# A change to a kernel

A Trainium2 kernel in Tile for eight cores. Each change is traced through the code before it is run; then its result is given, and at the end why.

## The inputs

From the reference program:

~~~python
kernel_name = 'mk_seq_postln_d1_jaxref_r8_7fd003'
~~~

The reference program's inputs, by name, type and shape, before any split over the cores:

~~~text
L0_attn_x: bfloat16 [8, 256, 128]
L0_ffn_wqkv: bfloat16 [2, 128, 1536]
L0_ffn_q_scale: bfloat16 [2, 64]
L0_ffn_k_scale: bfloat16 [2, 64]
L0_ffn_wo: bfloat16 [2, 512, 128]
L0_ffn_ln_g: bfloat16 [2, 128]
L0_ffn_ln_b: bfloat16 [2, 128]
L0_ffn_w1: bfloat16 [2, 128, 682]
L0_ffn_b1: bfloat16 [2, 682]
L0_ffn_w2: bfloat16 [2, 341, 128]
L0_ffn_b2: bfloat16 [2, 128]
~~~

## The kernel

This version passes the check below.

~~~python
import math
from contextlib import ExitStack
import ml_dtypes
import numpy as np
import concourse.bass as bass
from concourse import mybir
F32 = mybir.dt.float32
BF = mybir.dt.bfloat16
ALU = mybir.AluOpType
ACT = mybir.ActivationFunctionType
AX = mybir.AxisListType
NEG = -1.0e30
LN_EPS = 1e-5
SS_SCALE = float(2.0**20)
R_BACK = float(2.0**10)
R_CLIP = 1e12 / R_BACK
LN_EXP_SET = "natural_log_exp_and_others"
GELU_SET = "gelu_and_others"
CT1 = 136
def input_shard_spec():
    return {"L0_attn_x": (("core_a", "core_b", "hbm"), None, None)}
def _consts():
    p = np.arange(128)
    ident = np.eye(128, dtype=np.float32)
    m0 = np.where((p[None, :] <= p[:, None]) & (p[:, None] - p[None, :] <= 64), 0.0, NEG)
    m1 = np.full((128, 128), NEG)
    for q in range(64):
        for c in range(64):
            if c <= q:
                m1[q, c] = 0.0
                m1[64 + q, 64 + c] = 0.0
            if c >= q:
                m1[q, 64 + c] = 0.0
                m1[64 + q, c] = 0.0
    cen = ident - 1.0 / 128.0
    ones_mean = np.full((128, 128), 1.0 / 128.0)
    mask4 = np.zeros((128, 4))
    mask4[p, (p // 8) % 4] = 1.0
    ind = np.zeros((128, 2))
    ind[:64, 0] = 1.0
    ind[64:, 1] = 1.0
    one = np.ones((128, 2))
    itop, ibot = ident.copy(), ident.copy()
    itop[64:] = 0.0
    ibot[:64] = 0.0
    pack = [ident, mask4, ind, one, m0, m0.T, m1, m1.T, cen, ones_mean, itop, ibot]
    names = ["ident", "mask4", "ind", "one", "m0", "mt0", "m1", "mt1", "cen", "mean", "itop", "ibot"]
    offs, o = {}, 0
    for n, a in zip(names, pack):
        offs[n] = (o, a.shape[1])
        o += a.shape[1]
    arr = np.concatenate(pack, axis=1).astype(ml_dtypes.bfloat16)
    n = 256
    dh = 64
    half = np.arange(0, dh, 2, dtype=np.float64)
    inv = 1.0 / 10000.0 ** (half / dh)
    t = np.arange(n, dtype=np.float64)
    fr = t[:, None] * inv[None, :]
    base = (half + 0.4 * dh) / (1.4 * dh)
    sc = base[None, :] ** ((t - n // 2) / 32.0)[:, None]
    cos, sin = np.cos(fr), np.sin(fr)
    tab = np.zeros((2, 128, 2, 2, 64))
    for s, f in ((0, sc * 8.0), (1, 1.0 / sc)):
        f = f * R_BACK
        c2 = np.concatenate([cos * f, cos * f], axis=1)
        s2 = np.concatenate([sin * f, -sin * f], axis=1)
        tab[:, :, 0, s, :] = c2.reshape(2, 128, 64)
        tab[:, :, 1, s, :] = s2.reshape(2, 128, 64)
    tab = tab.transpose(1, 0, 2, 3, 4).reshape(128, 512).astype(np.float32)
    return arr, offs, tab
def kernel(tc, ins, outs):
    nc = tc.nc
    E = mybir.EngineType
    with ExitStack() as st:
        sb = st.enter_context(tc.tile_pool(name="sb", bufs=1))
        wk = st.enter_context(tc.tile_pool(name="wk", bufs=2))
        ps = st.enter_context(tc.tile_pool(name="ps", bufs=8, space=bass.MemoryType.PSUM))
        st.enter_context(tc.manual_schedule(engines={E.PE, E.Activation, E.DVE, E.Pool, E.SP}))
        _body(tc, nc, sb, wk, ps, ins, outs)
def _body(tc, nc, sb, wk, ps, ins, outs):
    x_in = ins["L0_attn_x"]
    wqkv_in, wo_in = ins["L0_ffn_wqkv"], ins["L0_ffn_wo"]
    w1_in, w2_in = ins["L0_ffn_w1"], ins["L0_ffn_w2"]
    carr, offs, tabarr = _consts()
    cdram = nc.inline_tensor(carr, name="consts_bf")
    tdram = nc.inline_tensor(tabarr, name="rope_tab")
    def bank(shape, dt=F32):
        return ps.tile(shape, dt, name="bank")
    V, S, G, T = nc.vector, nc.scalar, nc.gpsimd, nc.tensor
    mm = T.matmul
    acc = dict(start=False, stop=True, skip_group_check=True)
    ct1 = sb.tile([128, CT1], BF, name="ct1")
    ct2 = sb.tile([128, carr.shape[1] - CT1], BF, name="ct2")
    xt = sb.tile([128, 2, 128], BF, name="xt")
    nc.scalar.dma_start(out=ct1[:], in_=cdram[:, 0:CT1])
    nc.sync.dma_start(out=xt[:], in_=x_in[0].rearrange("(p two) d -> p two d", two=2))
    S.preload_act_table_set(LN_EXP_SET)
    def C(n):
        o, w = offs[n]
        return ct1[:, o : o + w] if o < CT1 else ct2[:, o - CT1 : o - CT1 + w]
    ident = C("ident")
    W, WO, W1, W2 = [], [], [], []
    for l in range(2):
        W.append(sb.tile([128, 3, 8, 64], BF, name=f"wqkv{l}"))
        WO.append(sb.tile([128, 4, 128], BF, name=f"wo{l}"))
        W1.append(sb.tile([128, 2, 384], BF, name=f"w1_{l}"))
        W2.append(sb.tile([128, 3, 128], BF, name=f"w2_{l}"))
    tabf = sb.tile([128, 512], F32, name="tabf")
    qsk = sb.tile([128, 2, 2, 64], BF, name="qsk")
    lnr = sb.tile([4, 128], BF, name="lnr")
    b1r = sb.tile([1, 2, 2, 384], BF, name="b1r")
    b2r = sb.tile([2, 2, 128], BF, name="b2r")
    b2f = sb.tile([1, 128], BF, name="b2f")
    onesz = sb.tile([2, 257], BF, name="onesz")
    xv = sb.tile([128, 16, 9], BF, name="xv")
    H = [sb.tile([128, 257], BF, name=f"h{l}") for l in range(2)]
    OT = [sb.tile([128, 4, 257], BF, name=f"ot{l}") for l in range(2)]
    U = [sb.tile([128, 3, 257], BF, name=f"u{l}") for l in range(2)]
    epst = sb.tile([128, 1], F32, name="epst")
    V.memset(epst[:], LN_EPS)
    mhalf = sb.tile([128, 1], F32, name="mhalf")
    V.memset(mhalf[:], -0.5)
    G.memset(xv[:], 1.0)
    G.memset(onesz[:], 1.0)
    G.memset(onesz[:, 0:1], 0.0)
    G.memset(onesz[0:1, 0:1], 1.0)
    G.memset(b2r[:], 0.0)
    G.memset(H[0][:, 0:1], 0.0)
    G.memset(H[0][0:64, 256:257], 0.0)
    G.memset(b1r[:, :, :, 341:384], 0.0)
    for l in range(2):
        G.memset(W1[l][:, :, 341:384], 0.0)
        G.memset(W2[l][:, 2, :], 0.0)
        G.memset(OT[l][:, :, 0:1], 0.0)
        G.memset(U[l][:, :, 0:1], 0.0)
    nc.sync.dma_start(out=tabf[:], in_=tdram[:, :])
    for s, nm in ((0, "L0_ffn_q_scale"), (1, "L0_ffn_k_scale")):
        nc.sync.dma_start(out=qsk[:, :, s, :], in_=ins[nm][:, :].unsqueeze(0).to_broadcast([128, 2, 64]))
    nc.sync.dma_start(out=W[0][:].rearrange("p s h d -> p (s h d)"), in_=wqkv_in[0])
    nc.sync.dma_start(out=ct2[:], in_=cdram[:, CT1:])
    for l in range(2):
        if l:
            nc.sync.dma_start(out=W[l][:].rearrange("p s h d -> p (s h d)"), in_=wqkv_in[l])
        for g in range(2):
            nc.sync.dma_start(
                out=WO[l][64 * g : 64 * g + 64, :, :],
                in_=wo_in[l, 256 * g : 256 * g + 256, :].rearrange("(i d) m -> d i m", d=64),
            )
        nc.sync.dma_start(out=W1[l][:, :, 0:341], in_=w1_in[l].rearrange("p (s c) -> p s c", s=2))
        if not l:
            nc.sync.dma_start(out=lnr[0:2, :], in_=ins["L0_ffn_ln_g"][:, :])
            nc.sync.dma_start(out=lnr[2:4, :], in_=ins["L0_ffn_ln_b"][:, :])
            nc.sync.dma_start(
                out=b1r[:, :, :, 0:341], in_=ins["L0_ffn_b1"][:, :].rearrange("l (s c) -> l s c", s=2).unsqueeze(0)
            )
            for f in range(2):
                fs = slice(64 * f, 64 * f + 64)
                nc.sync.dma_start(out=b2r[f : f + 1, :, fs], in_=ins["L0_ffn_b2"][:, fs].unsqueeze(0))
            nc.sync.dma_start(out=b2f[:], in_=ins["L0_ffn_b2"][1:2, :])
        nc.sync.dma_start(out=W2[l][:, 0:2, :], in_=w2_in[l, 0:256, :].rearrange("(c p) m -> p c m", p=128))
        nc.sync.dma_start(out=W2[l][0:85, 2, :], in_=w2_in[l, 256:341, :])
    def ln_tok(src_ap, out_ap, tag):
        stt = wk.tile([128, 6], F32, name="bst_" + tag)
        V.bn_stats(stt[:], src_ap)
        mv = wk.tile([128, 2], F32, name="bmv_" + tag)
        V.bn_aggr(mv[:], stt[:])
        r = wk.tile([128, 1], F32, name="rs_" + tag)
        if tag == "z":
            ve = wk.tile([128, 1], F32, name="ve_" + tag)
            G.tensor_tensor(ve[:], mv[:, 1:2], epst[:], op=ALU.add)
            G.tensor_tensor(r[:], ve[:], mhalf[:], op=ALU.pow)
        else:
            lv = wk.tile([128, 1], F32, name="lv_" + tag)
            S.activation(lv[:], mv[:, 1:2], ACT.Ln, bias=epst[:])
            S.activation(r[:], lv[:], ACT.Exp, scale=-0.5)
        V.tensor_scalar(out_ap, src_ap, mv[:, 0:1], r[:], op0=ALU.subtract, op1=ALU.mult)
    RS = [None, None]
    def prep_rs(l):
        rs = sb.tile([128, 8], F32, name=f"wors{l}")
        V.tensor_reduce(rs[:], WO[l][:].rearrange("p i (f m) -> p (i f) m", f=2), axis=AX.X, op=ALU.add)
        V.tensor_scalar(rs[:], rs[:], -1.0 / 128.0, None, op0=ALU.mult)
        RS[l] = rs
    x0 = sb.tile([128, 2, 128], BF, name="x0")
    xTs = sb.tile([128, 128], BF, name="xTs")
    xm4 = sb.tile([128, 4, 128], BF, name="xm4")
    pxT = [bank([128, 128]), bank([128, 128])]
    for b in pxT:
        mm(b[:], xt[:, 0, :], ident, start=True, stop=True)
    S.activation(xTs[:], pxT[0][:], ACT.Copy)
    V.tensor_tensor(
        xm4[:],
        pxT[1][:].unsqueeze(1).to_broadcast([128, 4, 128]),
        C("mask4").unsqueeze(2).to_broadcast([128, 4, 128]),
        op=ALU.mult,
    )
    S.activation(xv[:, :, 0:8], xt[:, 0, :].rearrange("p (h e) -> p h e", h=16), ACT.Copy)
    sc0 = 1.0 / math.sqrt(8.0)
    negm0 = sb.tile([128, 16], BF, name="negm0")
    P0 = sb.tile([128, 16, 64], BF, name="P0")
    sbk = []
    for rg in range(4):
        b = bank([128, 4, 64])
        sbk.append(b)
        r = slice(32 * rg, 32 * rg + 32)
        for sg in range(2):
            c = slice(64 * sg, 64 * sg + 64)
            mm(b[c, :, :], xTs[r, c], xm4[r, :, c], start=True, stop=True, tile_position=(32 * rg, 64 * sg))
    po = bank([128, 16, 9])
    for rg in range(4):
        V.tensor_reduce(negm0[:, 4 * rg : 4 * rg + 4], sbk[rg][:], axis=AX.X, op=ALU.max, negate=True)
    def s0_max(rg):
        for sg in range(2):
            c = slice(64 * sg, 64 * sg + 64)
            for j in range(4):
                k = 4 * rg + j
                mm(sbk[rg][c, j, :], negm0[c, k : k + 1].to_broadcast([64, 64]), ident[c, c], **acc)
        S.activation(P0[:, 4 * rg : 4 * rg + 4, :], sbk[rg][:], ACT.Exp, scale=sc0)
    def s0_pv(rg):
        for h in range(4 * rg, 4 * rg + 4):
            for sg in range(2):
                c = slice(64 * sg, 64 * sg + 64)
                mm(po[c, h, :], P0[c, h, :], xv[c, h, :], start=True, stop=True)
    s0_max(0)
    s0_max(1)
    for rg in range(4):
        if rg + 2 < 4:
            s0_max(rg + 2)
        s0_pv(rg)
    ln_tok(xt[:, 1, :], x0[:, 1, :], "a")
    prep_rs(0)
    rd0 = sb.tile([128, 16], F32, name="rd0")
    V.reciprocal(rd0[:], po[:, :, 8])
    a0 = sb.tile([128, 16, 8], F32, name="a0")
    V.tensor_tensor(a0[:], po[:, :, 0:8], rd0[:].unsqueeze(2).to_broadcast([128, 16, 8]), op=ALU.mult)
    r0 = sb.tile([128, 128], F32, name="r0")
    V.tensor_tensor(r0[:], a0[:].rearrange("p h e -> p (h e)"), xt[:, 0, :], op=ALU.add)
    ln_tok(r0[:], x0[:, 0, :], "b")
    pT0 = [bank([128, 2, 128]), bank([128, 2, 128])]
    for b in pT0:
        for par in (1, 0):
            mm(b[:, par, :], x0[:, par, :], ident, start=True, stop=True)
    pv = [b[:].rearrange("p r i -> p i r") for b in pT0]
    S.activation(H[0][0:64, 0:256].rearrange("p (i r) -> p i r", r=2), pv[0][0:64], ACT.Copy)
    V.tensor_copy(H[0][64:128, 1:257].rearrange("p (i r) -> p i r", r=2), pv[1][64:128])
    lnc = sb.tile([128, 4], F32, name="lnc")
    lbc = sb.tile([128, 2], BF, name="lbc")
    tab, WOC, B1C = [None] * 2, [None] * 2, [None] * 2
    def prep_tab(l):
        tb = sb.tile([128, 2, 2, 8, 64], BF, name=f"tab{l}")
        tab[l] = tb
        for t in range(2):
            for ab in range(2):
                o = 128 * (2 * t + ab)
                G.tensor_tensor(
                    tb[:, t, ab].rearrange("p (i s) d -> p i (s d)", s=2),
                    tabf[:, o : o + 128].unsqueeze(1).to_broadcast([128, 4, 128]),
                    qsk[:, l, :, :].rearrange("p s d -> p (s d)").unsqueeze(1).to_broadcast([128, 4, 128]),
                    op=ALU.mult,
                )
    def prep_ln():
        plc = bank([128, 4])
        mm(plc[:], lnr[:], ident[0:4, 0:4], start=True, stop=True)
        V.tensor_copy(lnc[:], plc[:])
        V.tensor_copy(lbc[:], plc[:, 2:4])
    def prep_wo(l):
        woc = sb.tile([128, 4, 2, 128], BF, name=f"woc{l}")
        rsv = RS[l][:].rearrange("p (i f) -> p i f", f=2)
        for f in range(2):
            same = slice(64 * f, 64 * f + 64)
            other = slice(64 - 64 * f, 128 - 64 * f)
            sbc = rsv[:, :, f : f + 1].to_broadcast([128, 4, 64])
            G.tensor_tensor(woc[:, :, f, same], WO[l][:, :, same], sbc, op=ALU.add)
            G.tensor_copy(woc[:, :, f, other], sbc)
        WOC[l] = woc
    def prep_bias(l):
        pb = bank([128, 6])
        for s in range(2):
            for c in range(3):
                k = 3 * s + c
                cs = slice(128 * c, 128 * c + 128)
                mm(pb[:, k : k + 1], b1r[0:1, l, s, cs], onesz[0:1, 1:2], start=(k == 0), stop=True, skip_group_check=True)
                mm(pb[:, k : k + 1], W1[l][:, s, cs], lbc[:, l : l + 1], **acc)
        b1c = sb.tile([128, 6], BF, name=f"b1c{l}")
        V.tensor_copy(b1c[:], pb[:])
        B1C[l] = b1c
    QK, VT = {}, {}
    def attention(l, t):
        Hl, Wl, tb = H[l], W[l], tab[l]
        c0 = 128 * t
        hT = Hl[:, c0 : c0 + 128]
        AB = wk.tile([128, 2, 4, 2, 2, 64], BF, name="AB")
        sqs, pqks = [], []
        for g in range(2):
            pqT = bank([128, 4, 128])
            for c in range(4):
                s, h = c % 2, 4 * g + 2 * (c // 2)
                mm(pqT[:, c, :], Wl[:, s, h : h + 2, :].rearrange("p h d -> p (h d)"), hT, start=True, stop=True)
            sq = wk.tile([128, 4, 128], BF, name=f"sq{g}")
            S.activation(sq[:], pqT[:], ACT.Square)
            sqs.append(sq)
        yield
        pss = bank([128, 16])
        for g in range(2):
            pqk = bank([128, 8, 64])
            mm(
                pqk[:].rearrange("p (h s) d -> p h s d", s=2),
                hT,
                Wl[:, 0:2, 4 * g : 4 * g + 4, :].rearrange("p s h d -> p h s d"),
                start=True,
                stop=True,
            )
            for c in range(4):
                k = 8 * g + 4 * (c // 2) + c % 2
                mm(pss[:, k : k + 3 : 2], sqs[g][:, c, :], C("ind"), start=True, stop=True)
            lns = wk.tile([128, 8], F32, name="lns")
            S.activation(lns[:], pss[:, 8 * g : 8 * g + 8], ACT.Ln, scale=SS_SCALE)
            rr = wk.tile([128, 8], F32, name="rr")
            S.activation(rr[:], lns[:], ACT.Exp, scale=-0.5)
            qn = wk.tile([128, 8, 64], BF, name="qn")
            V.scalar_tensor_tensor(
                qn[:], rr[:].unsqueeze(2).to_broadcast([128, 8, 64]), R_CLIP, pqk[:], op0=ALU.min, op1=ALU.mult
            )
            A = AB[:, 0, :, :, g, :].rearrange("p i s d -> p (i s) d")
            B = AB[:, 1, :, :, g, :].rearrange("p i s (f e) -> p (i s) f e", f=2)
            V.tensor_tensor(A, qn[:], tb[:, t, 0], op=ALU.mult)
            for f in range(2):
                es, eo = slice(32 * f, 32 * f + 32), 1 - f
                V.tensor_tensor(B[:, :, eo, :], qn[:, :, es], tb[:, t, 1, :, es], op=ALU.mult)
            yield
        pvv = bank([128, 512])
        mm(pvv[:], hT, Wl[:, 2, :, :], start=True, stop=True)
        v = wk.tile([128, 8, 64], BF, name=f"v{t}")
        S.activation(v[:].rearrange("p h d -> p (h d)"), pvv[:], ACT.Copy)
        VT[t] = v
        if t == 1:
            pvm = bank([128, 512])
            mm(pvm[0:64, :], Hl[:, 128:192], Wl[:, 2, :, :], start=True, stop=True)
            mm(pvm[64:128, :], Hl[:, 64:128], Wl[:, 2, :, :], start=True, stop=True)
            vm = wk.tile([128, 8, 64], BF, name="vmix")
            S.activation(vm[:].rearrange("p h d -> p (h d)"), pvm[:], ACT.Copy)
        yield
        qk = wk.tile([128, 4, 2, 128], BF, name=f"qk{t}")
        QK[t] = qk
        for hf in range(2):
            pr = bank([128, 2, 2, 128])
            for ii in range(2):
                i = 2 * hf + ii
                for s in range(2):
                    mm(pr[:, ii, s, :], AB[:, 0, i, s].rearrange("p g d -> p (g d)"), ident, start=True, stop=False)
                    mm(pr[:, ii, s, :], AB[:, 1, i, s].rearrange("p g d -> p (g d)"), ident, start=False, stop=True)
            S.activation(qk[:, 2 * hf : 2 * hf + 2, :, :], pr[:], ACT.Copy)
        yield
        k0 = QK[0]
        mS, mT = (C("m0"), C("mt0")) if t == 0 else (C("m1"), C("mt1"))
        negm = wk.tile([128, 8], BF, name="negm")
        pSs = []
        for g in range(2):
            pS = bank([128, 4, 128])
            mm(pS[:], ident, mS.unsqueeze(1).to_broadcast([128, 4, 128]), start=True, stop=True)
            pSs.append(pS)
        grs = [slice(0, 64), slice(64, 128)]
        for i in range(4):
            for g, gr in enumerate(grs):
                mm(pSs[g][:, i, 0:64], qk[gr, i, 0, :], qk[gr, i, 1, 0:64], **acc)
            for g, gr in enumerate(grs):
                if t == 1:
                    mm(pSs[g][0:64, i, 64:128], qk[gr, i, 0, 0:64], k0[gr, i, 1, 64:128], **acc)
                mm(pSs[g][64:128, i, 64:128], qk[gr, i, 0, 64:128], qk[gr, i, 1, 64:128], **acc)
        for g in range(2):
            pS = pSs[g]
            V.tensor_reduce(negm[:, 4 * g : 4 * g + 4], pS[:], axis=AX.X, op=ALU.max, negate=True)
        pSTs = []
        for g in range(2):
            pST = bank([128, 4, 128])
            mm(pST[:], ident, mT.unsqueeze(1).to_broadcast([128, 4, 128]), start=True, stop=True)
            pSTs.append(pST)
        for i in range(4):
            if t == 0:
                for g, gr in enumerate(grs):
                    mm(pSTs[g][0:64, i, :], qk[gr, i, 1, 0:64], qk[gr, i, 0, :], **acc)
                    mm(pSTs[g][64:128, i, 64:128], qk[gr, i, 1, 64:128], qk[gr, i, 0, 64:128], **acc)
            else:
                for g, gr in enumerate(grs):
                    mm(pSTs[g][0:64, i, :], qk[gr, i, 1, 0:64], qk[gr, i, 0, :], **acc)
                    mm(pSTs[g][64:128, i, 0:64], k0[gr, i, 1, 64:128], qk[gr, i, 0, 0:64], **acc)
                for g, gr in enumerate(grs):
                    mm(pSTs[g][64:128, i, 64:128], qk[gr, i, 1, 64:128], qk[gr, i, 0, 64:128], **acc)
        yield
        PT = []
        for g in range(2):
            for i in range(4):
                k = 4 * g + i
                mm(pSTs[g][:, i, :], negm[:, k : k + 1].to_broadcast([128, 128]), ident, **acc)
            pt = wk.tile([128, 4, 128], BF, name=f"pt{g}")
            S.activation(pt[:], pSTs[g][:], ACT.Exp)
            PT.append(pt)
        yield
        pd = bank([128, 8])
        pn = bank([128, 4, 128])
        for g in range(2):
            for i in range(4):
                mm(pd[:, 4 * g + i : 4 * g + i + 1], PT[g][:, i, :], C("one")[:, 0:1], start=True, stop=True)
        for i in range(4):
            for g, gr in enumerate(grs):
                h = 4 * g + i
                if t == 0:
                    mm(pn[gr, i, :], v[:, h, :], PT[g][:, i, :], start=True, stop=True)
                else:
                    mm(pn[gr, i, 0:64], vm[:, h, :], PT[g][:, i, 0:64], start=True, stop=True)
            if t == 1:
                for g, gr in enumerate(grs):
                    h = 4 * g + i
                    mm(pn[gr, i, 64:128], v[:, h, :], PT[g][:, i, 64:128], start=True, stop=True)
        rd = wk.tile([128, 8], BF, name="rd")
        with nc.allow_low_precision(reason="softmax denominators multiply bf16 values"):
            V.reciprocal(rd[:], pd[:])
        nsb = wk.tile([128, 4, 128], BF, name="nsb")
        S.activation(nsb[:], pn[:], ACT.Copy)
        pR = bank([128, 4, 128])
        for i in range(4):
            for g in range(2):
                k = 4 * g + i
                mm(pR[64 * g : 64 * g + 64, i, :], rd[:, k : k + 1].to_broadcast([128, 64]), ident, start=True, stop=True)
        V.tensor_tensor(OT[l][:, :, 1 + c0 : 129 + c0], nsb[:], pR[:], op=ALU.mult)
        yield
    PGA = {}
    def ffn_a(l, t):
        c0 = 128 * t
        ph = bank([128, 128])
        mm(ph[:], C("cen"), H[l][:, c0 : c0 + 128], start=True, stop=False)
        for f in range(2):
            o = c0 + 1 - f
            for i in range(4):
                mm(ph[:], WOC[l][:, i, f, :], OT[l][:, i, o : o + 128], start=False, stop=(f == 1 and i == 3))
        sq = wk.tile([128, 128], BF, name="hsq")
        S.activation(sq[:], ph[:], ACT.Square)
        pvr = bank([128, 128])
        mm(pvr[:], C("mean"), sq[:], start=True, stop=True)
        pg = bank([128, 3, 128])
        pa = bank([128, 3, 128])
        for pp, s in ((pg, 1), (pa, 0)):
            mm(pp[:], ident, B1C[l][:, 3 * s : 3 * s + 3].unsqueeze(2).to_broadcast([128, 3, 128]), start=True, stop=True)
        PGA[t] = pg, pa
        lv = wk.tile([128, 128], F32, name="hlv")
        S.activation(lv[:], pvr[:], ACT.Ln, bias=epst[:])
        r = wk.tile([128, 128], F32, name="hrs")
        S.activation(r[:], lv[:], ACT.Exp, scale=-0.5)
        hn = wk.tile([128, 128], BF, name="hn")
        V.scalar_tensor_tensor(hn[:], ph[:], lnc[:, l : l + 1], r[:], op0=ALU.mult, op1=ALU.mult)
        yield
        for pp, s in ((pg, 1), (pa, 0)):
            for c in range(3):
                mm(pp[:, c, :], W1[l][:, s, 128 * c : 128 * c + 128], hn[:], **acc)
        gl = wk.tile([128, 3, 128], BF, name="gl")
        S.activation(gl[:], pg[:], ACT.Gelu)
        V.tensor_tensor(U[l][:, :, 1 + c0 : 129 + c0], pa[:], gl[:], op=ALU.mult)
    def next_a(l, t):
        c0 = 128 * t
        n = 128 + t
        ph = bank([128, 129])
        mm(ph[:, 0:n], ident, H[l][:, c0 : c0 + n], start=True, stop=True)
        mm(ph[:, 0:n], b2r[:, l, :], onesz[:, c0 : c0 + n], **acc)
        for i in range(4):
            for f in range(2):
                rows = slice(64 * f, 64 * f + 64)
                o = c0 + 1 - f
                m = 128 + t * f
                mm(ph[rows, 0:m], WO[l][:, i, rows], OT[l][:, i, o : o + m], **acc)
        return ph
    def next_b(l, t, ph):
        c0 = 128 * t
        n = 128 + t
        for c in range(3):
            for f in range(2):
                rows = slice(64 * f, 64 * f + 64)
                o = c0 + 1 - f
                m = 128 + t * f
                mm(ph[rows, 0:m], W2[l][:, c, rows], U[l][:, c, o : o + m], **acc)
        V.tensor_copy(H[l + 1][:, c0 : c0 + n], ph[:, 0:n])
    mine = sb.tile([128, 2, 128], BF, name="mine")
    def final_a(t):
        c = slice(1 + 128 * t, 129 + 128 * t)
        pz = bank([128, 128])
        mm(pz[:], onesz[0:1, 1:129], b2f[:], start=True, stop=True)
        for hh in H:
            mm(pz[:], hh[:, 128 * t : 128 * t + 128], C("itop"), **acc)
            mm(pz[:], hh[:, c], C("ibot"), **acc)
        for i in range(4):
            mm(pz[:], OT[1][:, i, c], WO[1][:, i, :], **acc)
        return pz
    def final_b(t, pz):
        c = slice(1 + 128 * t, 129 + 128 * t)
        for k in range(3):
            mm(pz[:], U[1][:, k, c], W2[1][:, k, :], **acc)
        ln_tok(pz[:], mine[:, t, :], "z")
    prep_tab(0)
    prep_ln()
    prep_wo(0)
    for l in range(2):
        ga = [attention(l, 0), attention(l, 1)]
        fa = [ffn_a(l, 0), ffn_a(l, 1)]
        for t in (0, 0, 0, 1, 0, 1, 0, 1, 0, 1, 0, 1):
            next(ga[t])
        if l == 0:
            prep_rs(1)
            prep_bias(0)
            prep_tab(1)
            prep_wo(1)
        for t in (0, 1, 1):
            next(ga[t])
        next(fa[0])
        next(ga[1])
        next(fa[1])
        S.preload_act_table_set(GELU_SET)
        nx = [next_a(l, t) if l == 0 else final_a(t) for t in range(2)]
        for t in range(2):
            next(fa[t], None)
        if l == 0:
            S.preload_act_table_set(LN_EXP_SET)
            for t in range(2):
                next_b(l, t, nx[t])
            prep_bias(1)
        else:
            for t in range(2):
                final_b(t, nx[t])
    every = sb.tile([128, 8, 2, 128], BF, name="every")
    with tc.collective(replica_groups=[list(range(8))], shared_outs=[every[:]], sems=1) as cc:
        (recv,) = cc.sems
        cc.remote_dma_broadcast_einops(
            every[:].rearrange("p r t d -> p r (t d)"),
            mine[:].rearrange("p t d -> p (t d)"),
            remote_sem=recv,
            repeat="R p f -> S p R f",
        )
        cc.wait_inc(recv, 16, acquire=[every[:]])
    o = outs[0]
    for t in range(2):
        eng = nc.sync if t == 0 else nc.scalar
        eng.dma_start(
            out=o[:, 128 * t : 128 * t + 128, :].rearrange("r p d -> p r d"),
            in_=every[:, :, t, :],
        )
~~~

## The check

Each version is built for the chip and then run in the instruction-level simulator with its race detector on. The run must end, and the outputs must be finite and agree with the reference within bounds. A version can fail by a data race, a semaphore race, a deadlock, NaN or inf, wrong values, a read of memory that it has not written, or a refusal by the build. The simulator fills memory that was never written with NaN and refuses most reads of bytes that still belong to an earlier tile. Tile gives a tile its slot at its first write; tiles of one tag take their slots in the order in which the code first writes them, while other ready work may be reordered; a deadlock over slots is found when the kernel is built.

## Change 1, to the kernel above

~~~diff
--- before.py
+++ after.py
@@ -76,8 +76,10 @@
         wk = st.enter_context(tc.tile_pool(name="wk", bufs=2))
         ps = st.enter_context(tc.tile_pool(name="ps", bufs=8, space=bass.MemoryType.PSUM))
         st.enter_context(tc.manual_schedule(engines={E.PE, E.Activation, E.DVE, E.Pool, E.SP}))
-        _body(tc, nc, sb, wk, ps, ins, outs)
-def _body(tc, nc, sb, wk, ps, ins, outs):
+        every = sb.tile([128, 8, 2, 128], BF, name="every")
+        cc = st.enter_context(tc.collective(replica_groups=[list(range(8))], shared_outs=[every[:]], sems=2))
+        _body(tc, nc, sb, wk, ps, cc, every, ins, outs)
+def _body(tc, nc, sb, wk, ps, cc, every, ins, outs):
     x_in = ins["L0_attn_x"]
     wqkv_in, wo_in = ins["L0_ffn_wqkv"], ins["L0_ffn_wo"]
     w1_in, w2_in = ins["L0_ffn_w1"], ins["L0_ffn_w2"]
@@ -118,8 +120,6 @@
     U = [sb.tile([128, 3, 257], BF, name=f"u{l}") for l in range(2)]
     epst = sb.tile([128, 1], F32, name="epst")
     V.memset(epst[:], LN_EPS)
-    mhalf = sb.tile([128, 1], F32, name="mhalf")
-    V.memset(mhalf[:], -0.5)
     G.memset(xv[:], 1.0)
     G.memset(onesz[:], 1.0)
     G.memset(onesz[:, 0:1], 0.0)
@@ -159,21 +159,24 @@
             nc.sync.dma_start(out=b2f[:], in_=ins["L0_ffn_b2"][1:2, :])
         nc.sync.dma_start(out=W2[l][:, 0:2, :], in_=w2_in[l, 0:256, :].rearrange("(c p) m -> p c m", p=128))
         nc.sync.dma_start(out=W2[l][0:85, 2, :], in_=w2_in[l, 256:341, :])
-    def ln_tok(src_ap, out_ap, tag):
+    junk = sb.tile([128, 512], BF, name="junk")
+    V.memset(junk[:], 0.0)
+    def warm(b, n, w):
+        for _ in range(n):
+            mm(b, junk[:, 0:128], junk[:, 0:w], start=True, stop=True)
+    def ln_stats(src_ap, tag, rows=slice(0, 128)):
         stt = wk.tile([128, 6], F32, name="bst_" + tag)
-        V.bn_stats(stt[:], src_ap)
+        V.bn_stats(stt[rows], src_ap)
         mv = wk.tile([128, 2], F32, name="bmv_" + tag)
-        V.bn_aggr(mv[:], stt[:])
+        V.bn_aggr(mv[rows], stt[rows])
         r = wk.tile([128, 1], F32, name="rs_" + tag)
-        if tag == "z":
-            ve = wk.tile([128, 1], F32, name="ve_" + tag)
-            G.tensor_tensor(ve[:], mv[:, 1:2], epst[:], op=ALU.add)
-            G.tensor_tensor(r[:], ve[:], mhalf[:], op=ALU.pow)
-        else:
-            lv = wk.tile([128, 1], F32, name="lv_" + tag)
-            S.activation(lv[:], mv[:, 1:2], ACT.Ln, bias=epst[:])
-            S.activation(r[:], lv[:], ACT.Exp, scale=-0.5)
-        V.tensor_scalar(out_ap, src_ap, mv[:, 0:1], r[:], op0=ALU.subtract, op1=ALU.mult)
+        lv = wk.tile([128, 1], F32, name="lv_" + tag)
+        S.activation(lv[rows], mv[rows, 1:2], ACT.Ln, bias=epst[rows])
+        S.activation(r[rows], lv[rows], ACT.Exp, scale=-0.5)
+        return mv, r
+    def ln_apply(src_ap, out_ap, st, rows=slice(0, 128)):
+        mv, r = st
+        V.tensor_scalar(out_ap, src_ap, mv[rows, 0:1], r[rows], op0=ALU.subtract, op1=ALU.mult)
     RS = [None, None]
     def prep_rs(l):
         rs = sb.tile([128, 8], F32, name=f"wors{l}")
@@ -184,8 +187,10 @@
     xTs = sb.tile([128, 128], BF, name="xTs")
     xm4 = sb.tile([128, 4, 128], BF, name="xm4")
     pxT = [bank([128, 128]), bank([128, 128])]
+    warm(pxT[0][:], 6, 128)
     for b in pxT:
         mm(b[:], xt[:, 0, :], ident, start=True, stop=True)
+    lna = ln_stats(xt[:, 1, :], "a")
     S.activation(xTs[:], pxT[0][:], ACT.Copy)
     V.tensor_tensor(
         xm4[:],
@@ -193,6 +198,7 @@
         C("mask4").unsqueeze(2).to_broadcast([128, 4, 128]),
         op=ALU.mult,
     )
+    ln_apply(xt[:, 1, :], x0[:, 1, :], lna)
     S.activation(xv[:, :, 0:8], xt[:, 0, :].rearrange("p (h e) -> p h e", h=16), ACT.Copy)
     sc0 = 1.0 / math.sqrt(8.0)
     negm0 = sb.tile([128, 16], BF, name="negm0")
@@ -226,15 +232,15 @@
         if rg + 2 < 4:
             s0_max(rg + 2)
         s0_pv(rg)
-    ln_tok(xt[:, 1, :], x0[:, 1, :], "a")
-    prep_rs(0)
     rd0 = sb.tile([128, 16], F32, name="rd0")
     V.reciprocal(rd0[:], po[:, :, 8])
     a0 = sb.tile([128, 16, 8], F32, name="a0")
     V.tensor_tensor(a0[:], po[:, :, 0:8], rd0[:].unsqueeze(2).to_broadcast([128, 16, 8]), op=ALU.mult)
     r0 = sb.tile([128, 128], F32, name="r0")
     V.tensor_tensor(r0[:], a0[:].rearrange("p h e -> p (h e)"), xt[:, 0, :], op=ALU.add)
-    ln_tok(r0[:], x0[:, 0, :], "b")
+    lnb = ln_stats(r0[:], "b")
+    prep_rs(0)
+    ln_apply(r0[:], x0[:, 0, :], lnb)
     pT0 = [bank([128, 2, 128]), bank([128, 2, 128])]
     for b in pT0:
         for par in (1, 0):
@@ -325,7 +331,7 @@
             V.tensor_tensor(A, qn[:], tb[:, t, 0], op=ALU.mult)
             for f in range(2):
                 es, eo = slice(32 * f, 32 * f + 32), 1 - f
-                V.tensor_tensor(B[:, :, eo, :], qn[:, :, es], tb[:, t, 1, :, es], op=ALU.mult)
+                (G if g == 0 else V).tensor_tensor(B[:, :, eo, :], qn[:, :, es], tb[:, t, 1, :, es], op=ALU.mult)
             yield
         pvv = bank([128, 512])
         mm(pvv[:], hT, Wl[:, 2, :, :], start=True, stop=True)
@@ -451,6 +457,7 @@
         for pp, s in ((pg, 1), (pa, 0)):
             for c in range(3):
                 mm(pp[:, c, :], W1[l][:, s, 128 * c : 128 * c + 128], hn[:], **acc)
+        yield
         gl = wk.tile([128, 3, 128], BF, name="gl")
         S.activation(gl[:], pg[:], ACT.Gelu)
         V.tensor_tensor(U[l][:, :, 1 + c0 : 129 + c0], pa[:], gl[:], op=ALU.mult)
@@ -478,65 +485,93 @@
                 mm(ph[rows, 0:m], W2[l][:, c, rows], U[l][:, c, o : o + m], **acc)
         V.tensor_copy(H[l + 1][:, c0 : c0 + n], ph[:, 0:n])
     mine = sb.tile([128, 2, 128], BF, name="mine")
-    def final_a(t):
-        c = slice(1 + 128 * t, 129 + 128 * t)
-        pz = bank([128, 128])
-        mm(pz[:], onesz[0:1, 1:129], b2f[:], start=True, stop=True)
-        for hh in H:
-            mm(pz[:], hh[:, 128 * t : 128 * t + 128], C("itop"), **acc)
-            mm(pz[:], hh[:, c], C("ibot"), **acc)
-        for i in range(4):
-            mm(pz[:], OT[1][:, i, c], WO[1][:, i, :], **acc)
+    def final_a(l, t):
+        pz = bank([128, 2, 128])
+        rows = slice(64 * t, 64 * t + 64)
+        for par in range(2):
+            o = 128 * t + par
+            ca, cb = slice(o, o + 127, 2), slice(o + 1, o + 128, 2)
+            mm(pz[rows, par, :], onesz[0:1, 1:65], b2f[:], start=(par == 0), stop=True, skip_group_check=True)
+            for hh in H:
+                mm(pz[rows, par, :], hh[:, ca], C("itop"), **acc)
+                mm(pz[rows, par, :], hh[:, cb], C("ibot"), **acc)
+            for i in range(4):
+                mm(pz[rows, par, :], OT[1][:, i, cb], WO[1][:, i, :], **acc)
         return pz
     def final_b(t, pz):
-        c = slice(1 + 128 * t, 129 + 128 * t)
-        for k in range(3):
-            mm(pz[:], U[1][:, k, c], W2[1][:, k, :], **acc)
-        ln_tok(pz[:], mine[:, t, :], "z")
+        rows = slice(64 * t, 64 * t + 64)
+        for par in range(2):
+            o = 1 + 128 * t + par
+            for k in range(3):
+                mm(pz[rows, par, :], U[1][:, k, o : o + 127 : 2], W2[1][:, k, :], **acc)
+        stt = wk.tile([128, 2, 6], F32, name="bst_z")
+        mv = wk.tile([128, 2, 2], F32, name="bmv_z")
+        for par in range(2):
+            V.bn_stats(stt[rows, par, :], pz[rows, par, :])
+        for par in range(2):
+            V.bn_aggr(mv[rows, par, :], stt[rows, par, :])
+        r = wk.tile([128, 2], F32, name="rs_z")
+        lv = wk.tile([128, 2], F32, name="lv_z")
+        S.activation(lv[rows], mv[rows, :, 1], ACT.Ln, bias=epst[rows])
+        S.activation(r[rows], lv[rows], ACT.Exp, scale=-0.5)
+        for par in range(2):
+            V.tensor_scalar(
+                mine[rows, par, :],
+                pz[rows, par, :],
+                mv[rows, par, 0:1],
+                r[rows, par : par + 1],
+                op0=ALU.subtract,
+                op1=ALU.mult,
+            )
     prep_tab(0)
     prep_ln()
     prep_wo(0)
     for l in range(2):
         ga = [attention(l, 0), attention(l, 1)]
         fa = [ffn_a(l, 0), ffn_a(l, 1)]
-        for t in (0, 0, 0, 1, 0, 1, 0, 1, 0, 1, 0, 1):
+        na = next_a if l == 0 else final_a
+        for t in (0, 0, 0, 1, 0, 1, 0, 1, 0, 1):
+            next(ga[t])
+        if l == 0:
+            prep_bias(0)
+        for t in (0, 1):
             next(ga[t])
         if l == 0:
             prep_rs(1)
-            prep_bias(0)
             prep_tab(1)
             prep_wo(1)
+            prep_bias(1)
         for t in (0, 1, 1):
             next(ga[t])
         next(fa[0])
         next(ga[1])
+        next(fa[0])
+        nx = [na(l, 0)]
         next(fa[1])
         S.preload_act_table_set(GELU_SET)
-        nx = [next_a(l, t) if l == 0 else final_a(t) for t in range(2)]
+        nx.append(na(l, 1))
+        next(fa[1])
         for t in range(2):
             next(fa[t], None)
-        if l == 0:
-            S.preload_act_table_set(LN_EXP_SET)
-            for t in range(2):
+        S.preload_act_table_set(LN_EXP_SET)
+        for t in range(2):
+            if l == 0:
                 next_b(l, t, nx[t])
-            prep_bias(1)
-        else:
-            for t in range(2):
+            else:
                 final_b(t, nx[t])
-    every = sb.tile([128, 8, 2, 128], BF, name="every")
-    with tc.collective(replica_groups=[list(range(8))], shared_outs=[every[:]], sems=1) as cc:
-        (recv,) = cc.sems
-        cc.remote_dma_broadcast_einops(
-            every[:].rearrange("p r t d -> p r (t d)"),
-            mine[:].rearrange("p t d -> p (t d)"),
-            remote_sem=recv,
-            repeat="R p f -> S p R f",
-        )
-        cc.wait_inc(recv, 16, acquire=[every[:]])
+                rows = slice(64 * t, 64 * t + 64)
+                cc.remote_dma_broadcast_einops(
+                    every[rows].rearrange("p r t d -> p r (t d)"),
+                    mine[rows].rearrange("p t d -> p (t d)"),
+                    remote_sem=cc.sems[t],
+                    repeat="R p f -> S p R f",
+                )
     o = outs[0]
     for t in range(2):
+        rows = slice(64 * t, 64 * t + 64)
+        cc.wait_inc(cc.sems[t], 16, acquire=[every[rows]])
         eng = nc.sync if t == 0 else nc.scalar
         eng.dma_start(
-            out=o[:, 128 * t : 128 * t + 128, :].rearrange("r p d -> p r d"),
-            in_=every[:, :, t, :],
+            out=o[:, 128 * t : 128 * t + 128, :].rearrange("r (p two) d -> p r (two d)", two=2),
+            in_=every[rows].rearrange("p r t d -> p r (t d)"),
         )
~~~

### Trace

1. Hunks in order.
 - `kernel`: `every` and the collective (`sems=2`) open before `_body`.
 - `mhalf` goes.
 - `junk` [128,512] and `warm` are new. `ln_tok` splits into `ln_stats` and `ln_apply`.
 - Six warm matmuls go into `pxT[0]`, and the "a" norm moves up.
 - `prep_rs(0)` moves between the "b" statistics and their use.
 - The rotary B product for `g == 0` goes to Pool.
 - `ffn_a` gains a second yield.
 - `final_a`/`final_b` use even and odd tokens, with `pz` [128,2,128] on 64 rows.
 - The step order changes, and `prep_bias` moves.
 - There are two 64-row broadcasts on `cc.sems[t]`, two waits and new output patterns.

2. New and removed names. Is anything still using `mhalf` or `ln_tok`? The only user of `mhalf` was the "z" branch, which is deleted. `ln_tok` had callers "a", "b" and "z", all replaced. `x0` is created before `xTs`, so `ln_apply(xt[:, 1, :], x0[:, 1, :], lna)` finds it. `epst` is set by `V.memset` before any Ln. The parameter `st` of `ln_apply` is the pair (mv, r), local to it.

3. Warm-up. `junk` is filled by `V.memset(junk[:], 0.0)` before the matmuls, so no NaN is streamed. Each writes [128,128] fp32, 512 bytes, with `start=True`; the real matmul into `pxT[0]` also has `start=True` and overwrites. All are on TensorE, and the Trainium skill's PSUM page says matmul writes land in issue order. The first outside reader of `pxT[0]` is the Copy into `xTs`, traced after the real write.

4. Early norms. `lna` needs `xt` and `epst`; Ln and Exp run under `S.preload_act_table_set(LN_EXP_SET)`. `prep_rs(0)` on VectorE waits for the `WO[0]` loads, which depend on no compute result, so the queue is delayed but not blocked for ever. `RS[0]` exists before `prep_wo(0)`.

5. Pool product. Are the operands legal there? `qn`, `tb` and `AB` are all SBUF, so the ban on PSUM is not met. Shapes: `B[:, :, eo, :]` is [128,8,32], `qn[:, :, es]` is [128,8,32], and so is the table slice. Could Pool wait on something behind it? Its queue holds `prep_tab(0)`, `prep_wo(0)`, then the products; `prep_wo(0)` needs only `RS[0]` and `WO[0]`. `prep_tab(1)` and `prep_wo(1)` follow `prep_rs(1)` in the code. VectorE writes A and Pool writes B at index 1, disjoint bytes. The PE reads of `AB[:, 1, i, s]` are traced afterwards, so they get waits for both engines. Reuse of the two `qn` slots waits for Pool's read as one more accessor.

6. Generator counts. `attention` has eight yields: squares 1, the g loop 2, then v, qk, scores, PT and the end. The first tuple gives t=0 six and t=1 four; `(0, 1)` makes 7 and 5; `(0, 1, 1)` makes 8 and 7; `next(ga[1])` makes 8. No bare `next` runs past the end. `ffn_a` now needs three calls: two bare `next` each, then `next(fa[t], None)` runs the Gelu part and takes the end quietly.

7. Bias moves. `prep_bias(0)` needs `lbc`, `b1r` and `W1[0]`; `prep_ln()` precedes it, and `B1C[0]` is set before `next(fa[0])`. `prep_bias(1)` needs `W1[1]`, loaded on the sync queue, with columns 341 to 383 zeroed by Pool. At the first call the live banks are the two `pSTs` of t=0, plus `pb`: three.

8. Banks in the FFN part. Can eight run out? `next(fa[0])` opens ph, pvr, pg, pa; after `hn` and `lv` only pg and pa stay needed. `next(ga[1])` adds pd, pn, pR, at most seven, and these close with its final multiply. `na(l,0)` adds one: three long-lived. `next(fa[1])` adds four: seven. `na(l,1)` comes after ph1 and pvr1 have their readers in the code, so six are long-lived, or eight even before those two free. Must any early write wait for a Gelu behind it? With a free-pool choice, no. If a slot of pg0 were taken by pg1 instead, Gelu 0 on ScalarE would need pg0, finished earlier on PE, and ScalarE's fa[1] Ln, whose pvr1 is written before pg1. No cycle there either.

9. Activation sets. Square, Ln and Exp of fa[1] are issued before `S.preload_act_table_set(GELU_SET)`; between that and the two Gelus nothing else goes to ScalarE. LN_EXP is then restored for both layers, so the Ln and Exp of `final_b` have their set.

10. Final indices. Token n = 128t + 2p + par. For t=0, par=0: `ca` is 0,2,…,126 and `cb` 1,3,…,127, 64 each. For t=1, par=1: o = 129, `ca` 129…255, `cb` 130…256, inside 257. The old sum took the top half at n and the bottom half at n+1; `ca` and `cb` do the same. `U` at o = 130 runs 130…256. H[1] column 256 is written by `next_b(0, 1)` with n = 129. At `final_a(1, 0)` the highest `OT[1]` column is 128, written by attention t=0.

11. Accumulation bits in `pz`. Suspicion: does par=1 without `start` add to stale data? The first matmul at par=0 has `start=True`, 64 rows, two quadrants; the skill's PSUM page says this clears the bits of the whole 2 KiB bank in the written quadrants. Par=0 then sets only columns 0–127. The par=1 bias finds columns 128–255 clear and overwrites; later ones add. No second start follows to wipe par 0. Only `pz[rows]` is read, so the unwritten half never matters. The bias matmul is K=1, M=64 at output partition 0 or 64, both legal column positions.

12. Norm of the last rows. `stt`, `mv`, `lv`, `r` are written and read on the same `rows`. Ln takes `mv[rows, :, 1]`, [64,2], with bias `epst[rows]`, [64,1]. `tensor_scalar` reads one PSUM tensor and two fp32 scalars at matching partitions. All PE writes to the bank precede `bn_stats` in the code, with the same-bank ordering tracked.

13. Collective. Broadcast t sends `mine[rows]`, both parities written just before, to `every[rows]` viewed [64,8,256]. Each half has its own semaphore, so t=1 cannot fill t=0's count. Does 16 hold for 64 rows? One broadcast to eight cores met 16 before; the DMA page ties completion to 16 engines, and a split by destination, 2 from each of 8 senders, would not depend on the rows. The Trainium skill does not give the remote rule, so some doubt stays. Opening early leaves `every` untouched locally until the waits; peers' early writes land in a buffer held from the start.

14. Output. `o` for t is viewed [64,8,256], row 128t + 2p + par, matching `mine`. The source `every[rows]` is [64,8,256]. Each output DMA follows its `wait_inc` with `acquire=[every[rows]]`, and the exit stack closes the collective after `_body`.

15. Weighing. No certain fault was met. The riskiest new access is the 64-row remote write read by the output DMA; `cc.wait_inc(cc.sems[t], 16, acquire=[every[rows]])` closes it, with a semaphore per half. The remaining doubt is the builder's treatment of a collective held open over the whole body and the count of 16. The forecast is a pass.

Verdict before the run: it passes the check (chance of passing: 75 in 100).

### Result

The version passed the check.

## Why change 1 passed

A near version read memory that it had not written, or went out of bounds:

~~~text
concourse.bass_interp.WorkerFailure: Worker process crashed during simulation: 1 (exit code 1), 2 (exit code 1), 3 (exit code 1), 4 (exit code 1), 5 (exit code 1), 6 (exit code 1), 7 (exit code 1), 8 (exit code 1)
Worker 1 raised RuntimeError: Attempt to read data for sbuf tensor ot0_133 (id: 28) accessed memory that's uninitialized
(The other workers' errors are in this exception's `raised`, and on stderr.)
~~~

From that version to this one:

~~~diff
--- before.py
+++ after.py
@@ -542,5 +542,5 @@
             prep_wo(1)
             prep_bias(1)
-        for t in (0, 1):
+        for t in (0, 1, 1):
             next(ga[t])
         next(fa[0])
~~~

The place where this rewrite could most easily have broken is the hand-driven step schedule. `attention` has eight yields, and only the eighth stage writes `OT[l][:, :, 1 + c0 : 129 + c0]`.

The change splits the old twelve-entry tuple. The lists now give `ga[1]` four steps, then one from `(0, 1)`, two from `for t in (0, 1, 1):` and one from `next(ga[1])`: eight. `ga[0]` gets six, one and one: eight. So columns 129 to 256 of `OT[0]` are written before `next(fa[1])`.

The near version has `(0, 1)` in that place, which leaves `ga[1]` at seven, stopped after `PT`; its last stage never runs. `ffn_a(0, 1)` then reads `OT[l][:, i, o : o + 128]` with o = 129, columns 129 to 256, or 128 to 255 for f = 1. Only column 0 has a memset, and t = 0 fills 1 to 128. The message names `ot0_133`, uninitialized, which is `OT[0]`; the reading instruction is not named, but `ffn_a(0, 1)` is likely, being the first reader in the code.

The deciding rule comes from the code: a generator stage that is never stepped emits nothing. The message shows the checker refusing the read. The earlier kernel also stepped `ga[1]` eight times: five, two and one.

On a chip. No chip run of this version is shown, and a pass in the simulator leaves that open.

The trace in hindsight. The forecast was right. Step 6 decided it: it counts eight yields and eight steps for each generator, and its "`(0, 1, 1)` makes 8 and 7; `next(ga[1])` makes 8" is exactly what the near version breaks. It did not spell out that a missing step leaves `OT[0]` columns 129 to 256 unwritten.

Step 13 left the count of 16 for a 64-row push open; each of eight senders adds 2, whatever the rows, and the run passed. The pass also settles step 15's doubt about a collective held open over the whole body. Step 8 rested partly on an assumed free-pool choice of slots; the build found no deadlock.

To carry over. When a change re-cuts the lists that step generator stages by hand, total the steps each generator receives before every reader of its last stage and compare with its stages, since a stage not stepped leaves its output tile unwritten.
